# A change to a kernel

A Trainium2 kernel in Tile for eight cores. Each change is traced through the code before it is run; then its result is given, and at the end why.

## The inputs

From the reference program:

~~~python
kernel_name = 'mk_decoder_preln_d1_seqx_r8_4354c8'
~~~

The reference program's inputs, by name, type and shape, before any split over the cores:

~~~text
x: bfloat16 [4, 256, 256]
ctx_1024: bfloat16 [4, 256, 128]
L0_attn_w_atten: bfloat16 [768, 256]
L0_attn_w_proj: bfloat16 [256, 256]
L0_xattn_Wq: bfloat16 [128, 128]
L0_xattn_bq: bfloat16 [128]
L0_xattn_Wk: bfloat16 [128, 128]
L0_xattn_bk: bfloat16 [128]
L0_ffn_W_up: bfloat16 [1024, 256]
L0_ffn_W_gate: bfloat16 [1024, 256]
L0_ffn_W_down: bfloat16 [256, 1024]
~~~

## The kernel

This version passes the check below.

~~~python
import numpy as np
import ml_dtypes
import concourse.bass as bass
from concourse import mybir
BF = mybir.dt.bfloat16
F32 = mybir.dt.float32
I16 = mybir.dt.int16
A = mybir.AluOpType
ACT = mybir.ActivationFunctionType
X = mybir.AxisListType.X
ET = mybir.EngineType
NEG = -1.0e30
def input_shard_spec():
    b = ("core_a", "core_b")
    return {"x": (b, None, None), "ctx_1024": (b, None, None)}
def _consts():
    p = np.arange(128)
    theta = 10000.0 ** (-(2.0 * (p % 8)) / 16.0)
    ang = theta[:, None] * np.arange(256)[None, :]
    rope = np.concatenate([np.cos(ang), np.sin(ang)], axis=1)
    mb = np.where(np.arange(129)[None, :] > 2 * (p % 64)[:, None] + 1, NEG, 0.0)
    pm = ((p // 8) % 4)[:, None] == np.arange(4)[None, :]
    b = ml_dtypes.bfloat16
    return mb.astype(b), rope.astype(b), pm.astype(np.float32)
def kernel(tc, ins, outs):
    nc = tc.nc
    out = outs[0]
    mb_np, rope_np, pm_np = _consts()
    mb_d = nc.inline_tensor(mb_np, name="k_mask")
    rope_d = nc.inline_tensor(rope_np, name="k_rope")
    pm_d = nc.inline_tensor(pm_np, name="k_parity")
    with (
        tc.sbuf_pool(name="sb", bufs=1) as sb,
        tc.psum_pool(name="psW", bufs=1) as psW,
        tc.psum_pool(name="psA", bufs=3) as psA,
        tc.psum_pool(name="psS", bufs=4) as psS,
        tc.manual_schedule(engines={ET.PE, ET.Activation, ET.DVE, ET.Pool, ET.SP}),
    ):
        def bank(name, shape, dt=F32):
            return psA.tile(shape, dt, name=name, tag="m")
        def sbank(name, shape, dt=F32):
            return psS.tile(shape, dt, name=name, tag="s")
        T = lambda name, shape, dt=BF: sb.tile(shape, dt, name=name)
        mm = nc.tensor.matmul
        trn = nc.tensor.transpose
        ts, tt, stt = nc.vector.tensor_scalar, nc.vector.tensor_tensor, nc.vector.scalar_tensor_tensor
        act = nc.scalar.activation
        vcopy, scopy, pcopy = nc.vector.tensor_copy, nc.scalar.copy, nc.gpsimd.tensor_copy
        x_sb = T("x_sb", [128, 2, 256])
        ctx = T("ctx", [128, 2, 128])
        wq = T("wq", [128, 128])
        wk = T("wk", [128, 128])
        wT = T("wT", [128, 2, 768])
        wpT = T("wpT", [128, 2, 256])
        rope_t = T("rope_t", [128, 512])
        bq = T("bq", [128, 1])
        pm = T("pm", [128, 4], F32)
        mb = T("mb", [128, 129])
        wp = T("wp", [128, 2, 256])
        wu = T("wu", [128, 2, 1024])
        wg = T("wg", [128, 2, 1024])
        wd = T("wd", [128, 8, 256])
        nc.sync.dma_start(out=x_sb[:], in_=ins["x"][0].rearrange("(a p) d -> p a d", p=128))
        nc.scalar.preload_act_table_set("natural_log_exp_and_others")
        nc.scalar.dma_start(out=ctx[:], in_=ins["ctx_1024"][0].rearrange("(a p) d -> p a d", p=128))
        nc.scalar.dma_start(out=wq[:], in_=ins["L0_xattn_Wq"][:, :])
        nc.scalar.dma_start(out=wk[:], in_=ins["L0_xattn_Wk"][:, :])
        nc.sync.dma_start_transpose(out=wT[:], in_=ins["L0_attn_w_atten"][:, :])
        nc.sync.dma_start_transpose(out=wpT[:], in_=ins["L0_attn_w_proj"][:, :])
        nc.sync.dma_start_transpose(out=wu[:], in_=ins["L0_ffn_W_up"][:, :])
        nc.sync.dma_start_transpose(out=wg[:], in_=ins["L0_ffn_W_gate"][:, :])
        nc.sync.dma_start_transpose(out=wd[:], in_=ins["L0_ffn_W_down"][:, :])
        wsrc = T("wsrc", [128, 512])
        eps = T("eps", [128, 1], F32)
        nc.vector.memset(wsrc[:], 0.0)
        nc.vector.memset(eps[:], 1e-5)
        ident = T("ident", [128, 128])
        nc.gpsimd.memset(ident[:], 0.0)
        nc.gpsimd.affine_select(out=ident[:], in_=ident[:], compare_op=A.not_equal, fill=1.0, base=0, pattern=[[-1, 128]], channel_multiplier=1)
        nc.gpsimd.dma_start(out=bq[:], in_=ins["L0_xattn_bq"].rearrange("(p o) -> p o", o=1))
        nc.gpsimd.dma_start(out=pm[:], in_=pm_d[:, :])
        nc.gpsimd.dma_start(out=rope_t[:], in_=rope_d[:, :])
        nc.gpsimd.dma_start(out=mb[:], in_=mb_d[:, :])
        nc.gpsimd.dma_start(out=wp[:], in_=ins["L0_attn_w_proj"].rearrange("(a p) d -> p a d", p=128))
        h_po = nc.gpsimd.snap(nc.gpsimd.partition_id() % 2)
        cosk, sink = rope_t[:, 0:256], rope_t[:, 256:512]
        ones = T("ones", [128, 128], F32)
        onec = T("onec", [128, 1])
        vx = T("vx", [128, 2, 16, 17])
        XA = T("XA", [128, 2, 256])
        XI = T("XI", [128, 2, 256])
        RM = T("RM", [128, 2, 256])
        msk = T("msk", [128, 128])
        sel = T("sel", [128, 64])
        ropq = T("ropq", [128, 2, 128])
        pcopy(sel[:], ident[:, bass.ds(h_po, 64, 2)])
        for i in range(2):
            pcopy(ropq[:, i, :], rope_t[:, i * 256 : i * 256 + 256][:, bass.ds(h_po, 128, 2)])
        pcopy(msk[:], mb[:, bass.ds(1 - h_po, 128)])
        nc.gpsimd.memset(vx[:, :, :, 16:17], 1.0)
        nc.gpsimd.memset(onec[:], 1.0)
        nc.gpsimd.memset(ones[:], 1.0)
        nc.gpsimd.memset(XI[:], 0.0)
        for i in range(2):
            pcopy(XI[:, i, 128 * i : 128 * i + 128], ident[:])
        wb = psW.tile([128, 512], F32, name="wb")
        def warm(n, w=512):
            for _ in range(n):
                mm(wb[:, 0:w], lhsT=wsrc[:, 0:128], rhs=wsrc[:, 0:w], start=True, stop=True)
        warm(3)
        h_pe = nc.tensor.snap(nc.tensor.partition_id() % 2)
        warm(4)
        st1 = T("st1", [128, 2, 6], F32)
        mv1 = T("mv1", [128, 2, 2], F32)
        rs1 = [T(f"rs1{i}", [128, 1], F32) for i in range(2)]
        xn = [T(f"xn{i}", [128, 256]) for i in range(2)]
        ctxT = T("ctxT", [128, 256], F32)
        g32 = T("g32", [128, 129], F32)
        t32 = T("t32", [128, 256], F32)
        xT = T("xT", [128, 2, 2, 128])
        for i in range(2):
            nc.vector.bn_stats(st1[:, i, :], x_sb[:, i, :])
            nc.vector.bn_aggr(mv1[:, i, :], st1[:, i, :])
            act(rs1[i][:], mv1[:, i, 1:2], ACT.Ln, bias=eps[:, 0:1])
            act(rs1[i][:], rs1[i][:], ACT.Exp, scale=-0.5)
        for i in range(2):
            ts(xn[i][:], x_sb[:, i, :], mv1[:, i, 0:1], rs1[i][:], op0=A.subtract, op1=A.mult)
        p_x = [bank(f"p_x{t}", [128, 2, 128], BF) for t in range(2)]
        p_ct = bank("p_ct", [128, 256], BF)
        def xtrans(t):
            for d in range(2):
                trn(p_x[t][:, d, :], xn[t][:, d * 128 : d * 128 + 128], ident[:])
        xtrans(0)
        for i in range(2):
            trn(p_ct[:, i * 128 : i * 128 + 128], ctx[:, i, :], ident[:])
        scopy(xT[:, 0], p_x[0][:])
        xtrans(1)
        vcopy(xT[:, 1], p_x[1][:])
        scopy(ctxT[:], p_ct[:])
        qp = bank("p_q", [128, 2, 128])
        for e in range(2):
            for d in range(2):
                mm(qp[:, e, :].rearrange("p (t q) -> p t q", t=2), lhsT=wT[:, d, e:256:2], rhs=xT[:, :, d, bass.ds(h_pe, 64, 2)], start=(d == 0), stop=(d == 1))
        kp = bank("p_k", [128, 2, 256])
        for e in range(2):
            for d in range(2):
                mm(kp[:, e, :].rearrange("p (t q) -> p t q", t=2), lhsT=wT[:, d, 256 + e : 512 : 2], rhs=xT[:, :, d, :], start=(d == 0), stop=(d == 1))
        qs = T("qs", [128, 2, 128])
        ks = T("ks", [128, 2, 256])
        scopy(qs[:], qp[:])
        p_g = bank("p_g", [128, 129])
        mm(p_g[:, 0:128], lhsT=wq[:], rhs=wk[:], start=True, stop=False, skip_group_check=True)
        mm(p_g[:, 128:129], lhsT=wk[:], rhs=bq[:], start=False, stop=True, skip_group_check=True)
        vcopy(g32[:], p_g[:])
        for e in range(2):
            scopy(ks[:, e, :], kp[:, e, :])
        vp = bank("p_v", [128, 2, 256])
        for t in range(2):
            for d in range(2):
                mm(vp[:, t, :], lhsT=xT[:, t, d, :], rhs=wT[:, d, 512:768], start=(d == 0), stop=(d == 1))
        p_t = bank("p_t", [128, 256])
        mm(p_t[:], lhsT=g32[:, 0:128], rhs=ctxT[:], start=True, stop=True)
        act(t32[:], p_t[:], ACT.Identity, bias=g32[:, 128:129])
        scopy(vx[:, :, :, 0:16], vp[:].rearrange("p t (h d) -> p t h d", d=16))
        qT = T("qT", [128, 2, 128])
        kT = T("kT", [128, 2, 256])
        qm = [T(f"qm{pr}", [128, 2, 2, 128]) for pr in range(2)]
        def rope(dst, src, c, s, n, nm):
            a, b = T("ra" + nm, [128, 2, n]), T("rb" + nm, [128, 2, n])
            tt(a[:], src[:], c.unsqueeze(1).to_broadcast([128, 2, n]), op=A.mult)
            tt(b[:], src[:], s.unsqueeze(1).to_broadcast([128, 2, n]), op=A.mult)
            tt(dst[:, 0, :], a[:, 0, :], b[:, 1, :], op=A.subtract)
            tt(dst[:, 1, :], a[:, 1, :], b[:, 0, :], op=A.add)
        def qmask(pr, a, eng):
            eng.tensor_scalar(qm[pr][:, :, a, :], qT[:], pm[:, 2 * pr + a : 2 * pr + a + 1], None, op0=A.mult)
        rope(qT, qs, ropq[:, 0, :], ropq[:, 1, :], 128, "q")
        for a in range(2):
            qmask(0, a, nc.vector)
            qmask(1, a, nc.gpsimd)
        rope(kT, ks, cosk, sink, 256, "k")
        idr = ident[:, 0:64].unsqueeze(1).to_broadcast([128, 2, 64])
        a2 = lambda ap: ap.rearrange("p (a q) -> p a q", a=2)
        def s_mask(s):
            mm(a2(s[:, 0:256])[:, :, 0:64], lhsT=msk[:], rhs=idr, start=True, stop=False, skip_group_check=True)
            mm(a2(s[:, 256:384]), lhsT=msk[:], rhs=idr, start=False, stop=False, skip_group_check=True)
        def s_qk(pr, js, ss):
            for e in range(2):
                for j, s in zip(js, ss):
                    r = slice(32 * j, 32 * j + 32)
                    mm(a2(s[:, 0:256]), lhsT=kT[r, e, 0:128], rhs=qm[pr][r, e, :, :], start=False, stop=False, skip_group_check=True)
            for e in range(2):
                for j, s in zip(js, ss):
                    r = slice(32 * j, 32 * j + 32)
                    mm(a2(s[:, 256:384]), lhsT=kT[r, e, 128:256], rhs=qm[pr][r, e, :, 64:128], start=False, stop=(e == 1), skip_group_check=True)
        PT = [[T(f"PT{pr}{j}", [128, 384]) for j in range(4)] for pr in range(2)]
        def s_exp(pr, j, s):
            act(PT[pr][j][:], s[:], ACT.Exp, scale=0.25)
        S0 = [sbank("s", [128, 384]) for _ in range(4)]
        for s in S0:
            s_mask(s)
        en = bank("p_en", [128, 2, 256])
        for i in range(2):
            mm(en[:, i, :], lhsT=t32[:, i * 128 : i * 128 + 128], rhs=ctxT[:], start=True, stop=True)
        nmx = T("nmx", [128, 2], F32)
        ea = T("ea", [128, 2, 256])
        es = T("es", [128, 2], F32)
        er = T("er", [128, 2], F32)
        nc.vector.tensor_reduce(nmx[:], en[:], axis=X, op=A.max, negate=True)
        s_qk(0, range(4), S0)
        s_exp(0, 0, S0[0])
        s_exp(0, 1, S0[1])
        for i in range(2):
            act(ea[:, i, :], en[:, i, :], ACT.Exp, bias=nmx[:, i : i + 1], accum_out=es[:, i : i + 1])
        p_xo = bank("p_xo", [128, 2, 128])
        for n in range(2):
            for t in range(2):
                mm(p_xo[:, n, t * 64 : t * 64 + 64], lhsT=x_sb[:, t, n * 128 : n * 128 + 128], rhs=sel[:], start=(n == 0 and t == 0), stop=(n == 1 and t == 1), skip_group_check=True)
        xoT = T("xoT", [128, 2, 128])
        vcopy(xoT[:], p_xo[:])
        asum = [T(f"asum{m}", [128, 1], F32) for m in range(3)]
        scl = [T(f"scl{m}", [128, 1], F32) for m in range(3)]
        inv = [T(f"inv{m}", [128, 1], F32) for m in range(3)]
        sgd = T("sgd", [128, 1], F32)
        wf = [
            lambda g: wu[:, :, g * 512 : g * 512 + 512],
            lambda g: wg[:, :, g * 512 : g * 512 + 512],
            lambda g: wd[:, g * 4 : g * 4 + 4, :],
        ]
        gsh = [[128, 2, 512], [128, 2, 512], [128, 4, 256]]
        aw = [T(f"aw{m}", [128, 2048]) for m in range(3)]
        tern = [[T(f"tn{m}{g}", gsh[m]) for g in range(2)] for m in range(3)]
        terni = [[T(f"ti{m}{g}", gsh[m], I16) for g in range(2)] for m in range(3)]
        def wabs(m):
            src = (wu, wg, wd)[m][:].rearrange("p a b -> p (a b)")
            for g in range(2):
                sl = slice(1024 * g, 1024 * g + 1024)
                ts(aw[m][:, sl].bitcast(I16), src[:, sl].bitcast(I16), 0x7FFF, None, op0=A.bitwise_and)
        def absum(m):
            p = bank(f"p_ab{m}", [128, 1])
            for b in range(16):
                mm(p[:], lhsT=aw[m][:, b * 128 : b * 128 + 128], rhs=onec[:], start=(b == 0), stop=(b == 15))
            return p
        def wtot(m):
            q = bank(f"p_sc{m}", [128, 1])
            mm(q[:], lhsT=ones[:], rhs=asum[m][:], start=True, stop=True)
            return q
        def wscale(m, q):
            ts(scl[m][:], q[:], 1.0 / 262144.0, 1e-8, op0=A.mult, op1=A.add)
            nc.vector.reciprocal(inv[m][:], scl[m][:])
        def tern1(m, g):
            ts(terni[m][g][:], wf[m](g), inv[m][:], -1.0, op0=A.mult, op1=A.max)
        def tern2(m, g):
            ts(tern[m][g][:], terni[m][g][:], 1.0, None, op0=A.min)
        def s1(g):
            ss = [sbank("s", [128, 384]) for _ in range(2)]
            for s in ss:
                s_mask(s)
            s_qk(1, (2 * g, 2 * g + 1), ss)
            return ss
        yp = None
        def av(pr, j):
            for a in range(2):
                h = 4 * j + 2 * pr + a
                mm(yp[:, h, :], lhsT=PT[pr][j][:, a * 128 : a * 128 + 128], rhs=vx[:, 0, h, :], start=(pr == 0 and j == 0 and a == 0), stop=False, skip_group_check=True)
            for a in range(2):
                h = 4 * j + 2 * pr + a
                mm(yp[64:128, h, :], lhsT=PT[pr][j][:, 256 + a * 64 : 320 + a * 64], rhs=vx[:, 1, h, :], start=False, stop=(pr == 1 and j == 3 and a == 1), skip_group_check=True)
        wabs(0)
        warm(1)
        pa0 = absum(0)
        vcopy(asum[0][:], pa0[:])
        wabs(1)
        ss = s1(0)
        s_exp(0, 2, S0[2])
        s_exp(0, 3, S0[3])
        s_exp(1, 0, ss[0])
        s_exp(1, 1, ss[1])
        q0 = wtot(0)
        wscale(0, q0)
        nc.vector.reciprocal(er[:], es[:])
        dg = T("dg", [128, 2, 128])
        for i in range(2):
            ts(dg[:, i, :], ident[:], er[:, i : i + 1], None, op0=A.mult)
        pat = bank("p_at", [128, 2, 256])
        for n in range(2):
            for m in range(2):
                mm(pat[:, n, m * 128 : m * 128 + 128], lhsT=ea[:, m, n * 128 : n * 128 + 128], rhs=dg[:, m, :], start=(n == 0 and m == 0), stop=(n == 1 and m == 1), skip_group_check=True)
        tern1(0, 0)
        vcopy(XA[:], pat[:])
        warm(1)
        ss = s1(1)
        s_exp(1, 2, ss[0])
        s_exp(1, 3, ss[1])
        p_m = bank("p_m", [128, 2, 256])
        for c in range(2):
            for n in range(2):
                mm(p_m[:, c, :], lhsT=wp[:, n, c * 128 : c * 128 + 128], rhs=XA[:, n, :], start=(n == 0), stop=(n == 1))
        yp = sbank("p_y", [128, 16, 17])
        vcopy(RM[:], p_m[:])
        av(0, 0)
        av(0, 1)
        accX = sbank("accX", [128, 256])
        accA = sbank("accA", [128, 256])
        for n in range(2):
            mm(accX[:], lhsT=xoT[:, n, :], rhs=XI[:, n, :], start=(n == 0), stop=False, skip_group_check=True)
        av(1, 0)
        for n in range(2):
            mm(accA[:], lhsT=xoT[:, n, :], rhs=XA[:, n, :], start=(n == 0), stop=False, skip_group_check=True)
        av(1, 1)
        av(0, 2)
        av(0, 3)
        yn = T("yn", [128, 256])
        yT = T("yT", [128, 2, 128])
        rl = T("rl", [128, 16], F32)
        def ynorm(c):
            hs = slice(c * 8, c * 8 + 8)
            nc.vector.reciprocal(rl[:, hs], yp[:, hs, 16])
            tt(yn[:, c * 128 : c * 128 + 128].rearrange("p (h d) -> p h d", d=16), yp[:, hs, 0:16], rl[:, hs].unsqueeze(2).to_broadcast([128, 8, 16]), op=A.mult)
        def ytrans(c):
            p = bank("p_yT", [128, 128], BF)
            trn(p[:], yn[:, c * 128 : c * 128 + 128], ident[:])
            vcopy(yT[:, c, :], p[:])
        def yproj(c):
            mm(accX[:], lhsT=yT[:, c, :], rhs=wpT[:, c, :], start=False, stop=(c == 1), skip_group_check=True)
            mm(accA[:], lhsT=yT[:, c, :], rhs=RM[:, c, :], start=False, stop=(c == 1), skip_group_check=True)
        tern2(0, 0)
        ynorm(0)
        warm(1)
        av(1, 2)
        ytrans(0)
        av(1, 3)
        ynorm(1)
        yproj(0)
        ytrans(1)
        yproj(1)
        pa1 = absum(1)
        def bn(src, nm):
            st = T("st" + nm, [128, 6], F32)
            mv = T("mv" + nm, [128, 2], F32)
            nc.vector.bn_stats(st[:], src)
            nc.vector.bn_aggr(mv[:], st[:])
            return mv
        def rstd(mv, nm):
            rs = T("rs" + nm, [128, 1], F32)
            act(rs[:], mv[:, 1:2], ACT.Ln, bias=eps[:, 0:1])
            act(rs[:], rs[:], ACT.Exp, scale=-0.5)
            return rs
        xAs = T("xAs", [128, 256], F32)
        mv2 = bn(accX[:], "2")
        scopy(xAs[:], accA[:])
        rs2 = rstd(mv2, "2")
        vcopy(asum[1][:], pa1[:])
        warm(1)
        q1 = wtot(1)
        tern1(0, 1)
        wscale(1, q1)
        x2p = T("x2p", [128, 256], F32)
        stt(x2p[:], xAs[:], rs2[:, 0:1], accX[:], op0=A.mult, op1=A.add)
        mv3 = bn(x2p[:], "3")
        rs3 = rstd(mv3, "3")
        tern2(0, 1)
        warm(3)
        x3 = T("x3", [128, 256])
        ts(x3[:], x2p[:], mv3[:, 0:1], rs3[:, 0:1], op0=A.subtract, op1=A.mult)
        p3 = bank("p_x3", [128, 2, 128], BF)
        for d in range(2):
            trn(p3[:, d, :], x3[:, d * 128 : d * 128 + 128], ident[:])
        x3T = T("x3T", [128, 2, 128])
        tern1(1, 0)
        vcopy(x3T[:], p3[:])
        tern2(1, 0)
        tern1(1, 1)
        tern2(1, 1)
        wabs(2)
        m2 = T("m2", [128, 1], F32)
        x2 = T("x2", [128, 256], F32)
        nc.gpsimd.tensor_tensor(m2[:], mv2[:, 0:1], rs2[:], op=A.mult)
        nc.gpsimd.tensor_scalar(x2[:], x2p[:], m2[:, 0:1], None, op0=A.subtract)
        hT = [T(f"hT{g}", [128, 4, 128]) for g in range(2)]
        sl_ = [T(f"silu{g}", [128, 4, 128]) for g in range(2)]
        ug = [[sbank(n, [128, 4, 128]) for n in ("up", "gp")] for g in range(2)]
        for g, k in [(0, 0), (1, 0), (0, 1), (1, 1)]:
            for e in range(4):
                for d in range(2):
                    mm(ug[g][k][:, e, :], lhsT=tern[k][g][:, d, e * 128 : e * 128 + 128], rhs=x3T[:, d, :], start=(d == 0), stop=(d == 1))
        pa2 = absum(2)
        vcopy(asum[2][:], pa2[:])
        q2 = wtot(2)
        wscale(2, q2)
        tt(sgd[:], scl[1][:], scl[2][:], op=A.mult)
        for g in range(2):
            act(sl_[g][:], ug[g][0][:], ACT.Silu, scale=scl[0][:])
        po = bank("p_o", [128, 256])
        for g in range(2):
            tt(hT[g][:], ug[g][1][:], sl_[g][:], op=A.mult)
            tern1(2, g)
            tern2(2, g)
        for e in range(8):
            mm(po[:], lhsT=hT[e // 4][:, e % 4, :], rhs=tern[2][e // 4][:, e % 4, :], start=(e == 0), stop=(e == 7))
        mine = T("mine", [128, 256])
        stt(mine[:], po[:], sgd[:, 0:1], x2[:], op0=A.mult, op1=A.add)
        every = T("every", [128, 8, 256])
        with tc.collective(replica_groups=[list(range(8))], shared_outs=[every[:]], sems=1) as cc:
            (recv,) = cc.sems
            cc.remote_dma_broadcast_einops(every[:], mine[:], remote_sem=recv, repeat="R p f -> S p R f")
            cc.wait_inc(recv, 16, acquire=[every[:]])
        ev = every[:].rearrange("p (b h) d -> p b (h d)", h=2)
        ov = out[:, :, :].rearrange("b (p h) d -> p b (h d)", h=2)
        nc.sync.dma_start(out=ov[0:64], in_=ev[0:64])
        nc.scalar.dma_start(out=ov[64:128], in_=ev[64:128])
~~~

## The check

Each version is built for the chip and then run in the instruction-level simulator with its race detector on. The run must end, and the outputs must be finite and agree with the reference within bounds. A version can fail by a data race, a semaphore race, a deadlock, NaN or inf, wrong values, a read of memory that it has not written, or a refusal by the build. The simulator fills memory that was never written with NaN and refuses most reads of bytes that still belong to an earlier tile. Tile gives a tile its slot at its first write; tiles of one tag take their slots in the order in which the code first writes them, while other ready work may be reordered; a deadlock over slots is found when the kernel is built.

## Change 1, to the kernel above

~~~diff
--- before.py
+++ after.py
@@ -12,7 +12,14 @@
 NEG = -1.0e30
 def input_shard_spec():
     b = ("core_a", "core_b")
-    return {"x": (b, None, None), "ctx_1024": (b, None, None)}
+    c = b + ("hbm",)
+    return {
+        "x": (b, None, None),
+        "ctx_1024": (b, None, None),
+        "L0_ffn_W_up": (c, None),
+        "L0_ffn_W_gate": (c, None),
+        "L0_ffn_W_down": (None, c),
+    }
 def _consts():
     p = np.arange(128)
     theta = 10000.0 ** (-(2.0 * (p % 8)) / 16.0)
@@ -57,35 +64,35 @@
         pm = T("pm", [128, 4], F32)
         mb = T("mb", [128, 129])
         wp = T("wp", [128, 2, 256])
-        wu = T("wu", [128, 2, 1024])
-        wg = T("wg", [128, 2, 1024])
-        wd = T("wd", [128, 8, 256])
+        ws = T("ws", [128, 3, 256])
         nc.sync.dma_start(out=x_sb[:], in_=ins["x"][0].rearrange("(a p) d -> p a d", p=128))
         nc.scalar.preload_act_table_set("natural_log_exp_and_others")
         nc.scalar.dma_start(out=ctx[:], in_=ins["ctx_1024"][0].rearrange("(a p) d -> p a d", p=128))
+        nc.scalar.dma_start(out=rope_t[:], in_=rope_d[:, :])
         nc.scalar.dma_start(out=wq[:], in_=ins["L0_xattn_Wq"][:, :])
-        nc.scalar.dma_start(out=wk[:], in_=ins["L0_xattn_Wk"][:, :])
         nc.sync.dma_start_transpose(out=wT[:], in_=ins["L0_attn_w_atten"][:, :])
         nc.sync.dma_start_transpose(out=wpT[:], in_=ins["L0_attn_w_proj"][:, :])
-        nc.sync.dma_start_transpose(out=wu[:], in_=ins["L0_ffn_W_up"][:, :])
-        nc.sync.dma_start_transpose(out=wg[:], in_=ins["L0_ffn_W_gate"][:, :])
-        nc.sync.dma_start_transpose(out=wd[:], in_=ins["L0_ffn_W_down"][:, :])
         wsrc = T("wsrc", [128, 512])
         eps = T("eps", [128, 1], F32)
         nc.vector.memset(wsrc[:], 0.0)
         nc.vector.memset(eps[:], 1e-5)
+        onec = T("onec", [128, 1])
+        ones = T("ones", [128, 128], F32)
+        nc.vector.memset(onec[:], 1.0)
+        nc.vector.memset(ones[:], 1.0)
         ident = T("ident", [128, 128])
         nc.gpsimd.memset(ident[:], 0.0)
         nc.gpsimd.affine_select(out=ident[:], in_=ident[:], compare_op=A.not_equal, fill=1.0, base=0, pattern=[[-1, 128]], channel_multiplier=1)
+        nc.gpsimd.dma_start(out=ws[:, 0, :], in_=ins["L0_ffn_W_up"][:, :])
+        nc.gpsimd.dma_start(out=ws[:, 1, :], in_=ins["L0_ffn_W_gate"][:, :])
+        nc.gpsimd.dma_start(out=ws[:, 2, :].rearrange("p (a e) -> p a e", a=2), in_=ins["L0_ffn_W_down"].rearrange("(a p) e -> p a e", p=128))
+        nc.gpsimd.dma_start(out=wk[:], in_=ins["L0_xattn_Wk"][:, :])
         nc.gpsimd.dma_start(out=bq[:], in_=ins["L0_xattn_bq"].rearrange("(p o) -> p o", o=1))
         nc.gpsimd.dma_start(out=pm[:], in_=pm_d[:, :])
-        nc.gpsimd.dma_start(out=rope_t[:], in_=rope_d[:, :])
         nc.gpsimd.dma_start(out=mb[:], in_=mb_d[:, :])
         nc.gpsimd.dma_start(out=wp[:], in_=ins["L0_attn_w_proj"].rearrange("(a p) d -> p a d", p=128))
         h_po = nc.gpsimd.snap(nc.gpsimd.partition_id() % 2)
         cosk, sink = rope_t[:, 0:256], rope_t[:, 256:512]
-        ones = T("ones", [128, 128], F32)
-        onec = T("onec", [128, 1])
         vx = T("vx", [128, 2, 16, 17])
         XA = T("XA", [128, 2, 256])
         XI = T("XI", [128, 2, 256])
@@ -98,8 +105,6 @@
             pcopy(ropq[:, i, :], rope_t[:, i * 256 : i * 256 + 256][:, bass.ds(h_po, 128, 2)])
         pcopy(msk[:], mb[:, bass.ds(1 - h_po, 128)])
         nc.gpsimd.memset(vx[:, :, :, 16:17], 1.0)
-        nc.gpsimd.memset(onec[:], 1.0)
-        nc.gpsimd.memset(ones[:], 1.0)
         nc.gpsimd.memset(XI[:], 0.0)
         for i in range(2):
             pcopy(XI[:, i, 128 * i : 128 * i + 128], ident[:])
@@ -131,12 +136,18 @@
             for d in range(2):
                 trn(p_x[t][:, d, :], xn[t][:, d * 128 : d * 128 + 128], ident[:])
         xtrans(0)
-        for i in range(2):
-            trn(p_ct[:, i * 128 : i * 128 + 128], ctx[:, i, :], ident[:])
         scopy(xT[:, 0], p_x[0][:])
         xtrans(1)
+        for i in range(2):
+            trn(p_ct[:, i * 128 : i * 128 + 128], ctx[:, i, :], ident[:])
         vcopy(xT[:, 1], p_x[1][:])
         scopy(ctxT[:], p_ct[:])
+        aw = T("aw", [128, 768])
+        ts(aw[:].bitcast(I16), ws[:].rearrange("p a b -> p (a b)").bitcast(I16), 0x7FFF, None, op0=A.bitwise_and)
+        p_g = bank("p_g", [128, 129])
+        mm(p_g[:, 0:128], lhsT=wq[:], rhs=wk[:], start=True, stop=False, skip_group_check=True)
+        mm(p_g[:, 128:129], lhsT=wk[:], rhs=bq[:], start=False, stop=True, skip_group_check=True)
+        vcopy(g32[:], p_g[:])
         qp = bank("p_q", [128, 2, 128])
         for e in range(2):
             for d in range(2):
@@ -148,12 +159,14 @@
         qs = T("qs", [128, 2, 128])
         ks = T("ks", [128, 2, 256])
         scopy(qs[:], qp[:])
-        p_g = bank("p_g", [128, 129])
-        mm(p_g[:, 0:128], lhsT=wq[:], rhs=wk[:], start=True, stop=False, skip_group_check=True)
-        mm(p_g[:, 128:129], lhsT=wk[:], rhs=bq[:], start=False, stop=True, skip_group_check=True)
-        vcopy(g32[:], p_g[:])
         for e in range(2):
             scopy(ks[:, e, :], kp[:, e, :])
+        p_ab = bank("p_ab", [128, 4])
+        for m in range(3):
+            for b in range(2):
+                mm(p_ab[:, m : m + 1], lhsT=aw[:, m * 256 + b * 128 : m * 256 + b * 128 + 128], rhs=onec[:], start=(m == 0 and b == 0), stop=(m == 2 and b == 1), skip_group_check=True)
+        asum = T("asum", [128, 3], F32)
+        vcopy(asum[:], p_ab[:, 0:3])
         vp = bank("p_v", [128, 2, 256])
         for t in range(2):
             for d in range(2):
@@ -161,6 +174,11 @@
         p_t = bank("p_t", [128, 256])
         mm(p_t[:], lhsT=g32[:, 0:128], rhs=ctxT[:], start=True, stop=True)
         act(t32[:], p_t[:], ACT.Identity, bias=g32[:, 128:129])
+        p_tot = bank("p_tot", [128, 4])
+        mm(p_tot[:, 0:3], lhsT=ones[:], rhs=asum[:], start=True, stop=True)
+        part = T("part", [128, 4], F32)
+        scopy(part[:, 0:3], p_tot[:, 0:3])
+        sums = T("sums", [128, 8, 4], F32)
         scopy(vx[:, :, :, 0:16], vp[:].rearrange("p t (h d) -> p t h d", d=16))
         qT = T("qT", [128, 2, 128])
         kT = T("kT", [128, 2, 256])
@@ -177,6 +195,10 @@
         for a in range(2):
             qmask(0, a, nc.vector)
             qmask(1, a, nc.gpsimd)
+        with tc.collective(replica_groups=[list(range(8))], shared_outs=[sums[:]], sems=1) as cc:
+            (recv,) = cc.sems
+            cc.remote_dma_broadcast_einops(sums[:], part[:], remote_sem=recv, repeat="R p f -> S p R f")
+            cc.wait_inc(recv, 16, acquire=[sums[:]])
         rope(kT, ks, cosk, sink, 256, "k")
         idr = ident[:, 0:64].unsqueeze(1).to_broadcast([128, 2, 64])
         a2 = lambda ap: ap.rearrange("p (a q) -> p a q", a=2)
@@ -217,40 +239,17 @@
                 mm(p_xo[:, n, t * 64 : t * 64 + 64], lhsT=x_sb[:, t, n * 128 : n * 128 + 128], rhs=sel[:], start=(n == 0 and t == 0), stop=(n == 1 and t == 1), skip_group_check=True)
         xoT = T("xoT", [128, 2, 128])
         vcopy(xoT[:], p_xo[:])
-        asum = [T(f"asum{m}", [128, 1], F32) for m in range(3)]
-        scl = [T(f"scl{m}", [128, 1], F32) for m in range(3)]
-        inv = [T(f"inv{m}", [128, 1], F32) for m in range(3)]
+        p_w = bank("p_w", [128, 3, 2, 128], BF)
+        for m in range(3):
+            for c in range(2):
+                trn(p_w[:, m, c, :], ws[:, m, c * 128 : c * 128 + 128], ident[:])
+        tot = T("tot", [128, 3], F32)
+        scl = T("scl", [128, 3], F32)
+        inv = T("inv", [128, 3], F32)
         sgd = T("sgd", [128, 1], F32)
-        wf = [
-            lambda g: wu[:, :, g * 512 : g * 512 + 512],
-            lambda g: wg[:, :, g * 512 : g * 512 + 512],
-            lambda g: wd[:, g * 4 : g * 4 + 4, :],
-        ]
-        gsh = [[128, 2, 512], [128, 2, 512], [128, 4, 256]]
-        aw = [T(f"aw{m}", [128, 2048]) for m in range(3)]
-        tern = [[T(f"tn{m}{g}", gsh[m]) for g in range(2)] for m in range(3)]
-        terni = [[T(f"ti{m}{g}", gsh[m], I16) for g in range(2)] for m in range(3)]
-        def wabs(m):
-            src = (wu, wg, wd)[m][:].rearrange("p a b -> p (a b)")
-            for g in range(2):
-                sl = slice(1024 * g, 1024 * g + 1024)
-                ts(aw[m][:, sl].bitcast(I16), src[:, sl].bitcast(I16), 0x7FFF, None, op0=A.bitwise_and)
-        def absum(m):
-            p = bank(f"p_ab{m}", [128, 1])
-            for b in range(16):
-                mm(p[:], lhsT=aw[m][:, b * 128 : b * 128 + 128], rhs=onec[:], start=(b == 0), stop=(b == 15))
-            return p
-        def wtot(m):
-            q = bank(f"p_sc{m}", [128, 1])
-            mm(q[:], lhsT=ones[:], rhs=asum[m][:], start=True, stop=True)
-            return q
-        def wscale(m, q):
-            ts(scl[m][:], q[:], 1.0 / 262144.0, 1e-8, op0=A.mult, op1=A.add)
-            nc.vector.reciprocal(inv[m][:], scl[m][:])
-        def tern1(m, g):
-            ts(terni[m][g][:], wf[m](g), inv[m][:], -1.0, op0=A.mult, op1=A.max)
-        def tern2(m, g):
-            ts(tern[m][g][:], terni[m][g][:], 1.0, None, op0=A.min)
+        ti = T("ti", [128, 3, 256], I16)
+        tw = T("tw", [128, 3, 256])
+        tern = T("tern", [128, 8, 3, 2, 128])
         def s1(g):
             ss = [sbank("s", [128, 384]) for _ in range(2)]
             for s in ss:
@@ -265,50 +264,52 @@
             for a in range(2):
                 h = 4 * j + 2 * pr + a
                 mm(yp[64:128, h, :], lhsT=PT[pr][j][:, 256 + a * 64 : 320 + a * 64], rhs=vx[:, 1, h, :], start=False, stop=(pr == 1 and j == 3 and a == 1), skip_group_check=True)
-        wabs(0)
-        warm(1)
-        pa0 = absum(0)
-        vcopy(asum[0][:], pa0[:])
-        wabs(1)
         ss = s1(0)
         s_exp(0, 2, S0[2])
         s_exp(0, 3, S0[3])
         s_exp(1, 0, ss[0])
         s_exp(1, 1, ss[1])
-        q0 = wtot(0)
-        wscale(0, q0)
+        nc.vector.tensor_reduce(tot[:], sums[:, :, 0:3].rearrange("p r m -> p m r"), axis=X, op=A.add)
+        ts(scl[:], tot[:], 1.0 / 262144.0, 1e-8, op0=A.mult, op1=A.add)
+        nc.vector.reciprocal(inv[:], scl[:])
+        for m in range(3):
+            ts(ti[:, m, :], p_w[:, m].rearrange("p c e -> p (c e)"), inv[:, m : m + 1], -1.0, op0=A.mult, op1=A.max)
+        ts(tw[:], ti[:], 1.0, None, op0=A.min)
+        with tc.collective(replica_groups=[list(range(8))], shared_outs=[tern[:]], sems=1) as cc:
+            (recv,) = cc.sems
+            cc.remote_dma_broadcast_einops(tern[:].rearrange("p r m c e -> p r (m c e)"), tw[:].rearrange("p m f -> p (m f)"), remote_sem=recv, repeat="R p f -> S p R f")
+            cc.wait_inc(recv, 16, acquire=[tern[:]])
         nc.vector.reciprocal(er[:], es[:])
         dg = T("dg", [128, 2, 128])
         for i in range(2):
             ts(dg[:, i, :], ident[:], er[:, i : i + 1], None, op0=A.mult)
+        yp = sbank("p_y", [128, 16, 17])
+        av(0, 0)
+        av(0, 1)
+        ss = s1(1)
+        s_exp(1, 2, ss[0])
+        s_exp(1, 3, ss[1])
         pat = bank("p_at", [128, 2, 256])
         for n in range(2):
             for m in range(2):
                 mm(pat[:, n, m * 128 : m * 128 + 128], lhsT=ea[:, m, n * 128 : n * 128 + 128], rhs=dg[:, m, :], start=(n == 0 and m == 0), stop=(n == 1 and m == 1), skip_group_check=True)
-        tern1(0, 0)
         vcopy(XA[:], pat[:])
         warm(1)
-        ss = s1(1)
-        s_exp(1, 2, ss[0])
-        s_exp(1, 3, ss[1])
+        av(1, 0)
         p_m = bank("p_m", [128, 2, 256])
         for c in range(2):
             for n in range(2):
                 mm(p_m[:, c, :], lhsT=wp[:, n, c * 128 : c * 128 + 128], rhs=XA[:, n, :], start=(n == 0), stop=(n == 1))
-        yp = sbank("p_y", [128, 16, 17])
         vcopy(RM[:], p_m[:])
-        av(0, 0)
-        av(0, 1)
+        av(1, 1)
+        av(0, 2)
+        av(0, 3)
         accX = sbank("accX", [128, 256])
         accA = sbank("accA", [128, 256])
         for n in range(2):
             mm(accX[:], lhsT=xoT[:, n, :], rhs=XI[:, n, :], start=(n == 0), stop=False, skip_group_check=True)
-        av(1, 0)
         for n in range(2):
             mm(accA[:], lhsT=xoT[:, n, :], rhs=XA[:, n, :], start=(n == 0), stop=False, skip_group_check=True)
-        av(1, 1)
-        av(0, 2)
-        av(0, 3)
         yn = T("yn", [128, 256])
         yT = T("yT", [128, 2, 128])
         rl = T("rl", [128, 16], F32)
@@ -323,9 +324,7 @@
         def yproj(c):
             mm(accX[:], lhsT=yT[:, c, :], rhs=wpT[:, c, :], start=False, stop=(c == 1), skip_group_check=True)
             mm(accA[:], lhsT=yT[:, c, :], rhs=RM[:, c, :], start=False, stop=(c == 1), skip_group_check=True)
-        tern2(0, 0)
         ynorm(0)
-        warm(1)
         av(1, 2)
         ytrans(0)
         av(1, 3)
@@ -333,7 +332,7 @@
         yproj(0)
         ytrans(1)
         yproj(1)
-        pa1 = absum(1)
+        warm(4)
         def bn(src, nm):
             st = T("st" + nm, [128, 6], F32)
             mv = T("mv" + nm, [128, 2], F32)
@@ -349,16 +348,11 @@
         mv2 = bn(accX[:], "2")
         scopy(xAs[:], accA[:])
         rs2 = rstd(mv2, "2")
-        vcopy(asum[1][:], pa1[:])
-        warm(1)
-        q1 = wtot(1)
-        tern1(0, 1)
-        wscale(1, q1)
+        tt(sgd[:], scl[:, 1:2], scl[:, 2:3], op=A.mult)
         x2p = T("x2p", [128, 256], F32)
         stt(x2p[:], xAs[:], rs2[:, 0:1], accX[:], op0=A.mult, op1=A.add)
         mv3 = bn(x2p[:], "3")
         rs3 = rstd(mv3, "3")
-        tern2(0, 1)
         warm(3)
         x3 = T("x3", [128, 256])
         ts(x3[:], x2p[:], mv3[:, 0:1], rs3[:, 0:1], op0=A.subtract, op1=A.mult)
@@ -366,12 +360,7 @@
         for d in range(2):
             trn(p3[:, d, :], x3[:, d * 128 : d * 128 + 128], ident[:])
         x3T = T("x3T", [128, 2, 128])
-        tern1(1, 0)
         vcopy(x3T[:], p3[:])
-        tern2(1, 0)
-        tern1(1, 1)
-        tern2(1, 1)
-        wabs(2)
         m2 = T("m2", [128, 1], F32)
         x2 = T("x2", [128, 256], F32)
         nc.gpsimd.tensor_tensor(m2[:], mv2[:, 0:1], rs2[:], op=A.mult)
@@ -382,21 +371,14 @@
         for g, k in [(0, 0), (1, 0), (0, 1), (1, 1)]:
             for e in range(4):
                 for d in range(2):
-                    mm(ug[g][k][:, e, :], lhsT=tern[k][g][:, d, e * 128 : e * 128 + 128], rhs=x3T[:, d, :], start=(d == 0), stop=(d == 1))
-        pa2 = absum(2)
-        vcopy(asum[2][:], pa2[:])
-        q2 = wtot(2)
-        wscale(2, q2)
-        tt(sgd[:], scl[1][:], scl[2][:], op=A.mult)
+                    mm(ug[g][k][:, e, :], lhsT=tern[:, 4 * g + e, k, d, :], rhs=x3T[:, d, :], start=(d == 0), stop=(d == 1))
         for g in range(2):
-            act(sl_[g][:], ug[g][0][:], ACT.Silu, scale=scl[0][:])
+            act(sl_[g][:], ug[g][0][:], ACT.Silu, scale=scl[:, 0:1])
         po = bank("p_o", [128, 256])
         for g in range(2):
             tt(hT[g][:], ug[g][1][:], sl_[g][:], op=A.mult)
-            tern1(2, g)
-            tern2(2, g)
         for e in range(8):
-            mm(po[:], lhsT=hT[e // 4][:, e % 4, :], rhs=tern[2][e // 4][:, e % 4, :], start=(e == 0), stop=(e == 7))
+            mm(po[:], lhsT=hT[e // 4][:, e % 4, :], rhs=tern[:, e, 2].rearrange("p c d -> p (c d)"), start=(e == 0), stop=(e == 7))
         mine = T("mine", [128, 256])
         stt(mine[:], po[:], sgd[:, 0:1], x2[:], op0=A.mult, op1=A.add)
         every = T("every", [128, 8, 256])
~~~

### Trace

1. The diff, in order.
   - Shard spec: up and gate are cut on axis 0, down on axis 1, by `b + ("hbm",)`.
   - Loads: `wu`, `wg`, `wd` and their transposing DMAs go. `ws [128,3,256]` comes in by three Pool DMAs. `rope_t` moves to the scalar queue, `wk` to Pool. `onec` and `ones` are memset on DVE.
   - `p_ct` transposes follow `xtrans(1)`. `aw [128,768]` and `p_g` move up.
   - New: `p_ab [128,4]`, `asum [128,3]`, `p_tot [128,4]`, `part [128,4]`, `sums [128,8,4]`, and a collective `part` to `sums`.
   - New: `p_w [128,3,2,128]` BF, `tot`, `scl`, `inv`, `ti`, `tw`, `tern [128,8,3,2,128]`, and a second collective.
   - `yp`, `av` and `s1(1)` are reordered; the old absum, wtot, tern1 and tern2 calls go; FFN operands are re-indexed.

2. Shards. W_up filled `wu [128,2,1024]` transposed, so it is [1024,256], and an eighth is [128,256], which matches `ws[:, 0, :]`. W_down is [256,1024], its eighth [256,128]; `"(a p) e -> p a e"` gives [128,2,128], matching the view of `ws[:, 2, :]`. Does shard order have to equal rank order? Hidden units are permuted equally in up, gate and down, and the result sums over them, so any consistent order gives the same output.

3. Moved loads. `onec` and `ones` are written before `p_ab` and `p_tot` read them. `wk`, `bq` and `rope_t` keep their names and are loaded ahead of `p_g`, `ropq` and `rope`. The Pool and scalar DMAs do not cast, since every tile keeps its source's type. This closes under the same tile names.

4. Banks of tag "m", three slots, in first-write order as far as p_m: p_x0, p_x1, p_ct, p_g, p_q, p_k, p_ab, p_v, p_t, p_tot, p_en, p_xo, p_w, p_at, p_m.
   - p_g needs p_x0, freed by `scopy(xT[:, 0], ...)`. p_q needs p_x1, freed by `vcopy(xT[:, 1], ...)`. p_k needs p_ct, freed by `scopy(ctxT...)`.
   - p_ab follows `vcopy(g32...)`; p_v follows `scopy(qs...)`; p_t follows both `ks` copies; p_tot follows `vcopy(asum...)`.
   - p_en takes p_t's slot, freed by `act(t32[:], p_t[:], ...)`, whose result p_en's own matmul reads.
   - `p_xo` takes p_tot's slot and `p_w` takes p_v's; `p_at` follows the two `ea` activations, whose results its own matmuls read.
   - The p_w slot stays held until the `ti` operations, which wait for the first collective. The next tiles come later on PE and nothing before the collective needs them. No cycle.

5. Tag "s", four slots. S0 takes four. `s1(0)` takes the two freed by `s_exp(0,0)` and `s_exp(0,1)`. `yp` takes S0[2], then `s1(1)` takes S0[3] and the first of the former pair, all freed by ACT exps ahead of `s_exp(1,2)`. accX and accA need `s_exp(1,1)` and `s_exp(1,2)`, both already issued without depending on them. The four `ug` tiles follow `yp`, the last score tile, accX and accA, whose readers precede `x3T` or do not wait on it. No cycle here either.

6. PSUM groups. In `p_ab`, only m=0, b=0 has `start`. The Trainium skill's PSUM page says that clears the bits of the whole bank on the written quadrants, so m=1 b=0 and m=2 b=0 overwrite and each b=1 adds. `p_tot[:, 0:3]` is one matmul. `yp` still starts with `av(0, 0)` and stops with `av(1, 3)`. `p_w` is 768 × 2 = 1536 bytes, within a 2 KiB bank, and its 128-column transposes form aligned pairs.

7. Ternary weights. `p_w[:, m, c, :]` holds input feature on partitions and local hidden unit in columns for m = 0, 1; `tern[:, 4 * g + e, k, d, :]` with x3T chunk d contracts correctly (first g=0,e=0; last rank 7). For m=2 the transpose puts hidden unit on partitions and 256 output features along the row, so `tern[:, e, 2]` matches `hT[e // 4][:, e % 4, :]`. Totals come from eight shards, 8 × 32768 = 262144, matching the divisor. Rounding to I16 and `min` are as before, with PSUM reads on VectorE legal.

8. First collective: who wrote every byte that it reads? The only write is `scopy(part[:, 0:3], p_tot[:, 0:3])`: 12 of 16 bytes per partition. The send is `cc.remote_dma_broadcast_einops(sums[:], part[:], ...)`, all four columns, on all eight cores. Is `part` column 3 filled elsewhere? `part` has its own name in a one-buffer pool; no memset or copy names it. So each core's DMA source includes 128 never-written words. They land as `sums[:, r, 3]` for r = 0 to 7.

9. Does column 3 reach arithmetic? `tensor_reduce(tot[:], sums[:, :, 0:3]...)` skips it, so `scl` and `inv` are finite and the output would be right. The read itself still happens in the DMA, and the check lists a read of unwritten memory as a failure of its own. With NaN-filled bytes it could alternatively be reported as NaN on the way; or pass if DMA sources are not examined.

10. Second collective. `tw` is written whole by `ts(tw[:], ti[:], ...)`, and `ti` by all three m, so 768 of 768 elements are sent. `tern` is acquired before matmul reads. Each block declares its own `cc.sems`; their physical numbers are not printed. `wait_inc(recv, 16, ...)` has the earlier form. Transposes beside remote writes can hang hardware, per the skill's hang page, but `wT` completes before `p_tot` is formed on PE; `wpT` may still be moving, and the printed lines do not show a wait.

11. Weighing. Slots, banks, indices and values close. The one fault certain on every schedule is the send of `part[:]` with column 3 unwritten. The forecast is a refusal of a read of never-written memory, with some doubt because no computation consumes those words.

Verdict before the run: it reads memory that it has not written, or goes out of bounds (chance of passing: 27 in 100).

### Result

The version read memory that it had not written, or went out of bounds.

~~~text
concourse.bass_interp.WorkerFailure: Worker process crashed during simulation: 5 (exit code 1), 7 (exit code 1), 8 (exit code 1)
Worker 5 raised RuntimeError: Attempt to read data for sbuf tensor part_247 (id: 44) accessed memory that's partially uninitialized
(The other workers' errors are in this exception's `raised`, and on stderr.)
~~~

## Trying a fix

Step 8 found this fault: worker 5's `part_247` is `part`, sent whole with column 3 unwritten. A repair can define that column before the send; one `memset` does so and keeps the 4-column layout of `part` and `sums`.

~~~diff
--- before.py
+++ after.py
@@ -178,4 +178,5 @@
         mm(p_tot[:, 0:3], lhsT=ones[:], rhs=asum[:], start=True, stop=True)
         part = T("part", [128, 4], F32)
+        nc.vector.memset(part[:, 3:4], 0.0)
         scopy(part[:, 0:3], p_tot[:, 0:3])
         sums = T("sums", [128, 8, 4], F32)
~~~

The `memset` writes column 3 and `scopy` writes columns 0 to 2, so all 16 bytes per partition are defined before the send, which Tile orders after both writers. It takes 4 bytes of an existing tile and no new slot. What remains is a fault that the crash hid, in the semaphores of the three collectives or in the values from the sharded weights. The traced arithmetic closes, so a pass is the likelier outcome. Chance of passing: 77 in 100.

The patched version passed the check.

The run confirms that one `memset` of `part[:, 3:4]` suffices in the simulator, and that no fault in semaphores or values was hidden behind the crash there; the patched version was not run on a chip. The patch cures the fault: every byte sent has a writer. It adds only that small write ahead of the send and gives up no part of the change. Making `part` and `sums` three columns wide is another place to mend, untested.

## Why change 1 failed

The rule comes from the check and its message: a collective's `repeat` send reads every byte of the source that it names, here the whole tile `part[:]`, so each of those bytes needs a writer, whatever the receivers later use. Before the change the only collective sent `mine[:]`, which `stt(mine[:], po[:], ...)` writes whole, so no padding column travelled.

On a chip the words would travel into `sums[:, r, 3]`, and the only reader, `nc.vector.tensor_reduce(tot[:], sums[:, :, 0:3]...)`, skips them. By the code the stray words reach no result, so only the checker objects to this read. No run shows the chip.

The trace in hindsight. The forecast was right, and step 8 decided it. The result settles step 9's doubt whether a DMA source is examined.

Recounted, the slots of step 5 hold: `yp` takes S0[2], and `s1(1)` takes S0[3] and then the slot of `s1(0)`'s first tile, all freed by exps ahead of `s_exp(1,2)`.

Step 10 left open the semaphore numbers and whether `wpT` is still moving. The failed run left both open; the patched version's pass reports no race in the simulator, but prints neither the numbers nor the time at which `wpT` lands. Step 2 argues from the printed shard spec that any consistent order serves, and the patched version, which keeps that spec, passed.

To carry over. When a tile is padded beyond its payload, check that every column which an instruction reads has a writer. A collective or another DMA that sends the tile whole reads the padding too, even where the receiver uses only the payload columns.
